# A change to a kernel

A Trainium2 kernel in raw Bass. Each change is traced through the code before it is run; then its result is given, and at the end why.

## The kernel

This version passes the check below. Parts that the changes do not touch are left out, as marked.

~~~python
from contextlib import ExitStack
import numpy as np
import concourse.bass as bass
from concourse import mybir
F = mybir.dt.float32
FR = mybir.dt.float32r
ALU = mybir.AluOpType
ACT = mybir.ActivationFunctionType
AX = mybir.AxisListType
NT, NC, D = 32, 8, 256
NG = 3 * NC
EPS = 1e-5
# ... lines 13 to 21 left out
def plan():
# ... lines 23 to 30 left out
    def tail(g, last, nxt, fill):
# ... lines 32 to 60 left out
        if g is not None:
            o.extend([("ht", g, 0), ("ht", g, 1)])
        on_()
        if last is not None:
            o.append(("ln2n", last))
        if nxt is not None:
            o.extend([("kt", nxt, 0), ("kt", nxt, 1)])
        while fill:
            more()
    def second_norm(g, t):
        if g // NC < 2:
            steps = {2: [("ln2g", g, 0), ("ln2g", g, 1)]}
        else:
            steps = {0: [("xl", g), ("fxg", g, 0)], 1: [("fx", g, 0)], 2: [("fxg", g, 1), ("fx", g, 1), ("xst", g)],
                     4: [("fln", g)], 5: [("fn", g, 0), ("fn", g, 1)], 7: [("fm", g, 0)]}
# ... lines 76 to 127 stand in the diff
        return ([piece(l, "w1", 0) + piece(l, "w1", 2), piece(l, "w1", 1) + piece(l, "w2", 0)],
                [piece(l, "w1", 3) + piece(l, "w2", 1), piece(l, "w2", 2), piece(l, "w2", 3)])
    o.extend([("consts",), ("pin", 0), ("wmod", 0), ("silu",), ("cst2",)])
    o.extend([("pst", 0), ("mod", 0), ("pn", 0), ("pm", 0)])
    weights(0, "wq")
    o.extend([("xt", 0, 0), ("xt", 0, 1), ("rows", 0)])
    weights(0, "wk")
    o.append(("rowv", 0))
    weights(0, "wv")
    o.extend([("xb", 0), ("wmod", 1), ("wmod", 2), ("pin", 1), ("cin",)])
    tail(None, None, 0, [[("pst", 1), ("pn", 1), ("mod", 1)], [("pm", 1), ("mod", 2)], piece(0, "wo", 0)])
    for g in range(NG):
        l, c = divmod(g, NC)
        nxt = g + 1 if g + 1 < NG else None
# ... lines 142 to 151 left out
        if g == 0:
            ahead[3] += [("rows", 1), ("rowv", 1)]
        if c == NC - 1 and l < 2:
            ahead = [piece(l + 1, nm, 0) for nm in ("wq", "wk", "wv")]
            later = [piece(l + 1, "wo", 0)]
        if c == NC - 1 and l == 2:
            ahead = [piece(3, "wqkv", p) for p in range(3)]
        if c == 1 and l == 1:
            later[1] += [("rows", 2), ("rowv", 2)]
        if l == 1 and c in (2, 3):
            ahead = [[("mod2", 3 * c - 4, h)] for h in (0, 1)]
        units(g, g - 1 if g else None, g - 2 if g > 1 else None, nxt, ahead)
# ... lines 164 to 177 stand in the diff
              10: [("fm", g - 1, 0), ("fm", g - 1, 1)], 12: [("fxg", g, 0)], 13: [("fx", g, 0)], 14: [("fxg", g, 1)],
              15: [("fx", g, 1), ("xst", g)], 17: [("fln", g)], 18: [("fn", g, 0)], 19: [("fn", g, 1)], 20: [("fm", g, 0), ("fm", g, 1)]}
    for l in range(2):
        o.append(("table", l))
        attention(o, l, behind, early)
        if l == 0:
            o.append(("rowsB", 1))
        hidden(o, l)
        behind = {1: [("fe", 0, NC - 1, 0), ("fe", 0, NC - 1, 1)]}
    o.append(("end",))
    return o
ROUND = {
    "PE": [("bx", None, 3), ("bs", 0, 0), ("bw", 1, -1), ("bt", 0, 1), ("bq", None, 2), ("bw", 2, -1), ("bs", 1, 0),
# ... lines 191 to 204 left out
def attention(o, l, behind, early):
    first, last = NT * l, NT * l + NT - 1
# ... lines 207 to 252 left out
        for hb in range(6):
# ... lines 254 to 265 left out
        for hb in range(6):
# ... lines 267 to 275 left out
        for hb in range(6):
# ... lines 277 to 311 left out
EVENTS = {
    "cin": ["cin"], "silu": ["mod_x", "mod_s"], "mod": ["mod_pe", "mod_b"], "mod2": ["mod2"],
    "rows": ["om"], "pst": ["p_ag", "p_rs"], "pn": ["p_n"], "pm": ["p_m0", "p_m1"],
    "xt": ["xt_pe", "xt_hi", "xt_lo"], "xb": ["xb"], "proj": ["proj_pe", "proj"], "feat": ["feat_pe", "feat"],
    "vp": ["vp_pe", "vp"], "kt": ["kt_pe", "kt"], "scan": ["scan", "qz"], "den": ["den_pe", "den"], "rec": ["rec"],
# ... lines 317 to 323 stand in the diff
    "bqa": ["bq_a"], "bqv": ["bq_v"], "br0": ["br0"], "brot": ["brot"], "bkk": ["bk_pe"], "bka": ["bk_a"], "bkv": ["bk_s"], "bl": ["bl"],
    "bn": ["bk_n"], "bkr": ["bk_v"], "bv": ["bv_pe"], "bva": ["bv"], "bt": ["bt_pe"], "bqt": ["bt_q"], "bkt": ["bt_k"],
    "bs": ["bs_pe"], "sx": ["sm_x"], "bias": ["sm_v"], "se": ["sm_a"], "rp": ["rden"], "bp": ["bp"], "bw": ["bw_pe"], "bwa": ["bw_a"],
    "bwv": ["bw_v"], "bm": ["bm_pe"], "bo": ["bo_a"], "bol": ["bo_v"], "bwo": ["bwo_pe"], "bwx": ["bwo"],
    "fg": ["fg"], "fxb": ["fxb"], "fnn": ["fnn"], "ft": ["ft_pe"], "fth": ["ft_hi"], "ftl": ["ft_lo"], "fgate": ["fgate_pe"],
    "fgl": ["gelu"], "fup": ["fup_pe"], "fgg": ["fgg"], "frh": ["frh"], "flo": ["flo"], "fdn": ["fdn_pe"], "fe": ["fe"], "fo": ["fo"],
# ... lines 330 to 336 stand in the diff
    return out
def build(nc, ctx, ins, out):
    order = plan()
    count, nth = {}, {}
    staged = [tuple(key) for kind, *key in order if kind == "wstage"]
    assert staged == [tuple(key) for kind, *key in order if kind == "wload"]
    def lo_by_vector(*piece):
        return staged.index(piece) % 2 == 0
# ... lines 345 to 348 left out
    S = {ev: ctx.enter_context(nc.semaphore("s_" + ev)) for ev in count}
    def on(ev, *key):
        return S[ev], nth[(ev, *key)]
    def semaphore(name):
        return ctx.enter_context(nc.semaphore("s_" + name))
    def sb(name, shape, dt=F):
        return ctx.enter_context(nc.sbuf_tensor(name, shape, dt))
# ... lines 356 to 358 left out
    R = sb("R", [128, 6, 512], FR)
    G = sb("G", [128, 25, 512])
    VT = sb("VT", [128, 1600])
# ... lines 362 to 365 left out
    CST = sb("CST", [128, 5, 128])
# ... lines 367 to 376 left out
    PS = ctx.enter_context(nc.psum_tensor("PS", [128, 8, 512], F))
    V = VT[:, 0:1536].rearrange("p (t e) -> p t e", t=4)
# ... lines 379 to 381 left out
    IDN, BM, HM, CM, SG = (CST[:, i, :] for i in range(5))
# ... lines 383 to 386 left out
    def FK(m):
        return G[:, 6 + m, :]
# ... lines 389 to 392 left out
    def AW(n):
        return G[:, 12 + n % 4, :]
    def Z(g, i):
        return G[:, 16 + 2 * (g % 2) + i, :]
    def HF(n):
        return G[:, 20 + n % 2, :]
# ... lines 399 to 422 left out
    def GG(n):
        return G[:, 6 + n % 3, :]
    def XO(c, i):
        return G[:, 9 + 2 * (c % 2) + i, :]
# ... lines 427 to 430 left out
    bank, held = {}, {}
    TAKES = {"xt": "xt_lo", "proj": "proj", "feat": "feat", "vp": "vp", "kt": "kt", "pairs": "mask", "den": "den",
             "wo": "wo", "ht": "ht_lo", "up": "relu",
             "bx": "bx_lo", "bq": "bq_v", "bkk": "bk_n", "bv": "bv", "bt": None, "bs": "sm_a", "bw": None,
             "bwo": "bwo",
             "ft": "ft_lo", "fgate": "gelu", "fup": "fgg"}
    ring, former, at = [4, 5, 6, 7], {}, 0
# ... lines 438 to 443 stand in the diff
            former[3] = ("att", *key)
        if kind == "bol":
# ... lines 446 to 456 stand in the diff
            else:
                b = fixed if q is None else fixed[q]
            place = (kind, *key) if q is None else (kind, *key, q)
            bank[place] = b
            held[place] = former.get(b)
            former[b] = (taken, key[0], 2 * key[1] + q) if kind == "bs" else (taken, key[0]) if kind == "bt" else (taken, *key)
    def P(kind, *key):
        return PS[:, bank[(kind, *key)], :]
    def given_back(kind, *key):
        return on(*held[(kind, *key)])
    def has_former(kind, *key):
        return held[(kind, *key)] is not None
# ... lines 469 to 472 left out
    s_rows = semaphore("rows")
# ... lines 474 to 510 left out
        for at, n, q, _ in w_src(ph, nm, p):
# ... lines 512 to 540 left out
    def bcast(ap, n):
        return ap.unsqueeze(1).broadcast_to([128, n, ap.shape[1]])
    def inner(ap, n):
        return ap.unsqueeze(2).broadcast_to([128, ap.shape[1], n])
    def pair(ap):
        return ap.rearrange("p (t d) -> p t d", t=2)
# ... lines 547 to 574 left out
    def hb_at(n):
        return divmod(n, 8)
    def fhb_at(n):
        lc, hb = divmod(n, 6)
# ... lines 579 to 583 left out
        if kind in ("pst", "ln1", "ln2", "fln", "frs"):
# ... lines 585 to 592 left out
    def tensor(e):
        def mm(o, l, r, start):
            return e.matmul(o, l, r, start=start, stop=True, skip_group_check=True)
# ... lines 596 to 603 left out
        def bank_free(*step):
            if has_former(*step):
                e.wait_ge(*given_back(*step))
# ... lines 607 to 609 left out
        def mod(j):
# ... lines 611 to 613 left out
            else:
                e.wait_ge(*on("mod_b", j - 1))
# ... lines 616 to 619 left out
        def xt(g, k):
# ... lines 621 to 641 left out
        def feat(g, i):
# ... lines 643 to 650 left out
            mm(P("feat", g, i), HM, SQ(i), False).then_inc(S["feat_pe"], 1)
        def vp(g, i):
            if g % NC == 0:
                weights_ready(g // NC, "wv")
            bank_free("vp", g, i)
            p = P("vp", g, i)
# ... lines 657 to 661 left out
        def kt(g, i):
            e.wait_ge(*on("feat", g, 3))
            bank_free("kt", g, i)
            p = P("kt", g, i)
            for j in range(2):
                for m in range(2):
                    t = tr(p[:, D * j + 128 * m:D * j + 128 * m + 128], FK(m)[:, 128 * (2 * i + j):128 * (2 * i + j) + 128])
# ... lines 669 to 681 stand in the diff
        def half_free(g, j):
            if j % 2 == 0:
                if g or j:
                    e.wait_ge(*on("att", *half_before(g, j // 2)))
        def inter(g, j):
# ... lines 687 to 689 left out
            for m in range(2):
                mm(num(m, j), SBD[:, tile % 2, m, :], FQ(m, 0)[:, 128 * j:128 * j + 128], j % 2 == 0 and m == 0)
        def sums(g, t):
            j = t // 2
            tile = 4 * g + j
            if t % 4 == 0:
                if tile % 16 == 0:
# ... lines 697 to 709 stand in the diff
            if j % 2 == 0:
                e.wait_ge(*on("kt", g, j // 2))
                e.wait_ge(*on("vp", g, j // 2))
            if tile % 16:
                e.wait_ge(*on("sbd", *tile_before(g, j)))
            elif tile:
                e.wait_ge(*on("sbd", *divmod(tile - 2, 4)))
            for m in range(2):
                t = mm(PS[:, 2, 128 * m:128 * m + 128].rearrange("p (q a d) -> p q a d", q=4, a=2),
                       tile_of(QF, j)[:, 128 * m:128 * m + 128], V5[:, j, 4 * m:4 * m + 4, 0:3:2, :], tile % 16 == 0 and m == 0)
            t.then_inc(S["state_pe"], 1)
        def den(g, i):
            e.wait_ge(*on("qz", g, 1))
            bank_free("den", g, i)
# ... lines 724 to 726 left out
        def wo(g, i):
# ... lines 728 to 737 left out
        def ht(g, i):
            e.wait_ge(*on("ln1g", g, i))
# ... lines 740 to 744 left out
        def up(g, hb):
            if hb == 0:
                e.wait_ge(*on("ht_lo", g, 1))
            if g % NC == 0 and hb % 4 == 0:
                for p in (hb // 4, 2 + hb // 4):
                    for what in piece_ready(g // NC, "w1", p):
                        e.wait_ge(*what)
            bank_free("up", g, hb)
            for k in range(2):
                t = mm3(P("up", g, hb), wt("w1", 1024 * k + 128 * hb, 128), turned(g % 2, k, 0, 512), k == 0)
            t.then_inc(S["up_pe"], 1)
        def dn(g, hb):
            if hb == 0:
                if g:
# ... lines 759 to 764 stand in the diff
            e.wait_ge(*lo_event(g, hb))
            r = 2 * (n_hb(g, hb) % 3)
            for j in range(4):
                t = mm3(PS[:, j // 2, D * (j % 2):D * (j % 2) + D], (R[:, r, 128 * j:128 * j + 128], R[:, r + 1, 128 * j:128 * j + 128]),
                        wt("w2", 256 * hb, 256), hb == 0 and j % 2 == 0)
            t.then_inc(S["dn_pe"], 1)
        def bx(u):
# ... lines 772 to 805 left out
        def bt(u, i):
            e.wait_ge(*(on("brot", u, i)))
# ... lines 808 to 812 left out
        def bs(u, n):
# ... lines 814 to 818 left out
            for i in range(2):
                hp = 128 * (2 * n + i)
                for kb in range(0 if u % 16 else 1, 2):
                    for par in range(2):
                        rows = slice(64 * par, 64 * par + 64)
# ... lines 824 to 907 left out
    def scalar(e):
# ... lines 909 to 916 left out
        def turn_hi(step, key, slot, pe, hi):
            return e.copy(TH[:, slot, key[-1], 0:512], P(step, *key)).then_inc(S[hi], 1)
        def xt(g, k):
            e.wait_ge(*on("xt_pe", g, k))
            if g > 1 and k == 0:
                e.wait_ge(*on("up_pe", g - 2, 7))
# ... lines 923 to 936 left out
        def feat(g, i):
# ... lines 938 to 947 left out
            else:
                af(FK(m), p, ACT.Exp, bias=BLN).then_inc(S["feat"], 1)
        def kt(g, i):
            e.wait_ge(*on("kt_pe", g, i))
            e.wait_ge(*on("feat_pe", g, 3))
            e.copy(QF(i), P("kt", g, i)).then_inc(S["kt"], 1)
# ... lines 954 to 958 left out
        def att(g, i):
            e.wait_ge(*on("att", g, i))
            if i == 0:
                e.wait_ge(*on("vp_pe", g, 1))
            e.copy(TH[:, g % 2, :, 256 * i:256 * i + 256], pair(REC)).then_inc(S["at_hi"], 1)
        def ht(g, i):
            e.wait_ge(*on("ht_pe", g, i))
            e.wait_ge(*on("wo_pe", g, 1))
            e.copy(TH[:, g % 2, :, 256 * i:256 * i + 256], pair(P("ht", g, i))).then_inc(S["ht_hi"], 1)
        def up(g, hb):
            n = n_hb(g, hb)
            e.wait_ge(*on("up_pe", g, hb))
# ... lines 971 to 976 stand in the diff
                e.wait_ge(*on("bv_pe", u - 4))
            if u % NT >= 3:
                e.wait_ge(*on("bx_lo", u - 3))
            if u == NT:
                e.wait_ge(*on("fup_pe", 0, NC - 2, 5))
            a = 1 + SUB * (u % 4)
            e.copy(TH[:, 0, :, a:a + 128], P("bx", u)[:, 0:256].rearrange("p (k n) -> p k n", k=2)).then_inc(S["bx_hi"], 1)
        def bqa(u):
# ... lines 985 to 987 left out
            e.copy(QS(0), P("bq", u))
            if u % NT:
                e.wait_ge(*on("brot", u - 1, 0))
            af(SQB(0), P("bq", u), ACT.Square).then_inc(S["bq_a"], 1)
        def bka(u):
            e.wait_ge(*on("bk_pe", u))
            if u % NT:
                e.wait_ge(*on("brot", u - 1, 1))
            af(SQB(1), P("bkk", u), ACT.Square).then_inc(S["bk_a"], 1)
        def bl(u):
# ... lines 998 to 1005 left out
            af(s[:, 48:64], s[:, 16:32], ACT.Copy, scale=3.0).then_inc(S["bl"], 1)
        def bva(u):
# ... lines 1008 to 1012 left out
            e.copy(VB(u), P("bv", u)).then_inc(S["bv"], 1)
        def bqt(u):
# ... lines 1015 to 1017 left out
            e.copy(QT(u), P("bt", u, 0)).then_inc(S["bt_q"], 1)
        def bkt(u):
# ... lines 1020 to 1022 left out
            e.copy(KT(u), P("bt", u, 1)).then_inc(S["bt_k"], 1)
        def se(u, q):
# ... lines 1025 to 1028 left out
            if u == 0 and q:
                e.wait_ge(*on("zdone", NG - 2, 1))
# ... lines 1031 to 1037 left out
        def bwa(u, q):
# ... lines 1039 to 1041 left out
            if u % 16:
                e.copy(PT(q), P("bw", u, q)).then_inc(S["bw_a"], 1)
            else:
                e.copy(pair(PT(q))[:, :, 128:256], pair(P("bw", u, q))[:, :, 128:256]).then_inc(S["bw_a"], 1)
        def bo(u):
# ... lines 1047 to 1049 left out
            e.copy(R[:, 2 * (u % 3), :], PS[:, 7, :]).then_inc(S["bo_a"], 1)
        def fth(l, c, k):
# ... lines 1052 to 1056 left out
            e.copy(TH[:, c % 2, k, 0:512], P("ft", l, c, k)).then_inc(S["ft_hi"], 1)
# ... lines 1058 to 1065 left out
        def frh(l, c, hb):
# ... lines 1067 to 1070 left out
            e.copy(R[:, 2 * (n % 3), :], GG(n)).then_inc(S["frh"], 1)
# ... lines 1072 to 1076 left out
    def vector(e):
# ... lines 1078 to 1084 left out
        def tt(o, a, b, op):
            return e.tensor_tensor(o, a, b, op)
# ... lines 1087 to 1145 left out
        def mod(j):
# ... lines 1147 to 1155 left out
            i.then_inc(S["mod_b"], 1)
        def mod2(k, h):
            r = MOD[:, :, D * k:D * k + D]
            sg, ab = pair(PB(0)), pair(PB(1))
            if h == 0:
                e.wait_ge(*(on("p_m0", NC - 1) if k == 2 else on("mod2", 2, 1)))
                ts(sg, r, 0.0, 2.0, ALU.is_ge, ALU.mult)
                stt(ab, r, -1.0, r, ALU.mult, ALU.max).then_inc(S["mod2"], 1)
            else:
# ... lines 1165 to 1167 left out
                stt(r, sg, -1.0, ab, ALU.add, ALU.mult).then_inc(S["mod2"], 1)
# ... lines 1169 to 1175 left out
        def pm(c):
            b = c // 4
            e.wait_ge(*on("mod_b", 0))
# ... lines 1179 to 1181 left out
            tt(xpair(c, 1), pair(PB(1)), bcast(MOD[:, b, 0:D], 2), ALU.add).then_inc(S["p_m1"], 1)
# ... lines 1183 to 1186 left out
        def xt(g, k):
            turn_lo("xt", (g, k), g % 2, "xt_hi", "xt_lo")
        def ht(g, i):
            e.wait_ge(*on("ht_hi", g, i))
            cols = slice(256 * i, 256 * i + 256)
            tt(TL[:, g % 2, :, cols], pair(P("ht", g, i)), TH[:, g % 2, :, cols].bitcast(F), ALU.subtract).then_inc(S["ht_lo"], 1)
        def vp(g, i):
# ... lines 1194 to 1204 left out
            t.then_inc(S["vp"], 1)
        def scan(g, m):
            e.wait_ge(*on("feat", g, 2 + m))
            if g % 4:
                e.wait_ge(*on("scan", g - 1, m))
            n = mark(e.tensor_tensor_scan(SQ(m), ONE.broadcast_to([128, 512]), FK(m), CAR[:, m:m + 1] if g % 4 else 0.0,
                                          ALU.mult, ALU.add))
            e.wait_ge(own_v, n)
            e.tensor_copy(CAR[:, m:m + 1], SQ(m)[:, 511:512]).then_inc(S["scan"], 1)
        def rec(g, i, q):
            if q == 0:
                e.wait_ge(*on("den", g, i))
            c = REC[:, 128 * q:128 * q + 128]
            e.reciprocal(c, c).then_inc(S["rec"], 1)
        def pairs(g, t):
            e.wait_ge(*on("pairs_pe", g, t))
# ... lines 1221 to 1228 stand in the diff
            e.wait_ge(*on("sums_pe", g, 4 * i + 3))
            tt(REC, PS[:, 3, :], REC, ALU.mult).then_inc(S["att"], 1)
        def atl(g, i):
            e.wait_ge(*on("at_hi", g, i))
            cols = slice(256 * i, 256 * i + 256)
            tt(TL[:, g % 2, :, cols], pair(REC), TH[:, g % 2, :, cols].bitcast(F), ALU.subtract).then_inc(S["at_lo"], 1)
        def state(g, j):
            new = (4 * g + j + 1) % 2
            e.wait_ge(*on("state_pe", g, j))
            tt(SBD[:, new, :, :], pair(PS[:, 2, 0:256]), bcast(BM, 2), ALU.mult).then_inc(S["sbd"], 1)
        def wo(g, i):
            e.wait_ge(*on("wo_pe", g, i))
            e.wait_ge(*on("xb", g))
            if g >= 2 and i == 0:
                e.wait_ge(*on("zdone", g - 2, 1))
            tt(pair(Z(g, i)), pair(P("wo", g, i)), xpair(g % NC, i), ALU.add).then_inc(S["wo"], 1)
        def ztiles(g):
            return [[tile_of(lambda i: Z(g, i), j)] for j in range(4)]
        def ln1(g, i):
            e.wait_ge(*on("wo", g, i))
            stats(ztiles(g)[2 * i:2 * i + 2], ln_slot("ln1", (g, i)), "ln1_ag")
        def ln1n(g, i):
# ... lines 1251 to 1263 stand in the diff
        def fin(g, i):
            e.wait_ge(*on("dn_pe", g, 7))
            e.wait_ge(*on("hb2", g))
            tt(Z(g, i), PS[:, i, :], Z(g, i), ALU.add).then_inc(S["fin"], 1)
        def ln2(g):
            e.wait_ge(*on("fin", g, 1))
            stats(ztiles(g), ln_slot("ln2", (g,)), "ln2_ag")
        def ln2n(g):
            e.wait_ge(*on("ln2_rs", g))
            scaled(ztiles(g), ztiles(g), mv("ln2", g)).then_inc(S["ln2n"], 1)
        def fln(g):
            e.wait_ge(*on("zdone", g, 1))
            stats([[tile_of(PB, j)] for j in range(4)], ln_slot("fln", (g,)), "fln_ag")
# ... lines 1277 to 1283 left out
        def fn(g, i):
            c, js = g % NC, (2 * i, 2 * i + 1)
            e.wait_ge(*on("fln_rs", g))
            scaled([[tile_of(PB, j)] for j in js], [[X[:, 4 * c + j, :]] for j in js], mv("fln", g)[2 * i:2 * i + 2]).then_inc(S["fn"], 1)
        def fm(g, i):
# ... lines 1289 to 1294 left out
            tt(xpair(c, i), xpair(c, i), bcast(MOD[:, b, 3 * D:4 * D], 2), ALU.add).then_inc(S["fm1"], 1)
        def bxl(u):
# ... lines 1297 to 1310 left out
        def bqv(u):
# ... lines 1312 to 1316 left out
            tt(heads(SQB(0)), heads(P("bq", u)), bcast(TB[:, u % 3, 0:64], 8), ALU.mult).then_inc(S["bq_v"], 1)
        def bkv(u):
# ... lines 1319 to 1322 left out
            tt(s[:, 0:16], s[:, 0:16], TINY.broadcast_to([128, 16]), ALU.max).then_inc(S["bk_s"], 1)
        def bn(u):
            s = SM[:, u % 4, :]
            y, t = s[:, 16:32], s[:, 32:48]
            e.wait_ge(*on("bl", u))
# ... lines 1328 to 1338 left out
            tt(heads(QS(1)), heads(P("bkk", u)), inner(s[:, 24:32], 64), ALU.mult).then_inc(S["bk_n"], 1)
        def bkr(u):
            e.wait_ge(*on("bk_n", u))
            e.wait_ge(*on("tab", u))
            tt(heads(SQB(1)), heads(QS(1)), bcast(TB[:, u % 3, 128:192], 8), ALU.mult).then_inc(S["bk_v"], 1)
# ... lines 1344 to 1354 left out
        def bias(u, n):
            s, h = SM[:, u % 4, :], 4 * n
            e.wait_ge(*on("sm_x", u, n))
            tt(s[:, 40 + h:44 + h], s[:, 32 + h:36 + h], s[:, h:h + 4], ALU.mult).then_inc(S["sm_v"], 1)
        def bwv(u, q):
# ... lines 1360 to 1364 left out
            else:
                e.tensor_copy(pair(PT(q))[:, :, 128:256], pair(P("bw", u, q))[:, :, 128:256]).then_inc(S["bw_v"], 1)
# ... lines 1367 to 1370 left out
        def bol(u):
            r = 2 * (u % 3)
            e.wait_ge(*on("bo_a", u))
            tt(R[:, r + 1, :], PS[:, 7, :], R[:, r, :].bitcast(F), ALU.subtract).then_inc(S["bo_v"], 1)
# ... lines 1375 to 1387 left out
        def fgg(l, c, hb):
# ... lines 1389 to 1391 left out
            stt(GG(n), P("fup", l, c, hb), BC[:, (l + 1) % 2, hb:hb + 1], GG(n), ALU.add, ALU.mult).then_inc(S["fgg"], 1)
        def flo(l, c, hb):
            n = n_fhb(l, c, hb)
            r = 2 * (n % 3)
            e.wait_ge(*on("frh", l, c, hb))
            tt(R[:, r + 1, :], GG(n), R[:, r, :].bitcast(F), ALU.subtract).then_inc(S["flo"], 1)
        def fe(l, c, i):
            e.wait_ge(*on("fdn_pe", l, c, 5))
# ... lines 1400 to 1406 stand in the diff
    def gpsimd(e):
        own = [0]
        def mark(i):
            own[0] += 1
            i.then_inc(own_p, 1)
            return own[0]
        def tt(o, a, b, op):
            return e.tensor_tensor(o, a, b, op)
        def cin():
            e.memset(ZR, 0.0).then_inc(S["cin"], 1)
        def rows(l):
# ... lines 1418 to 1421 left out
            tt(om, SG.rearrange("p (a f) -> p a f", f=8), bcast(OMT[:, l % 2, :], 16), ALU.mult).then_inc(S["om"], 1)
        def rowsB(l):
            b1 = BC[:, (l + 1) % 2, :]
            if l == 0:
                e.wait_ge(*on("relu", 2 * NC - 1, 7))
            else:
                e.wait_ge(*on("relu", NG - 1, 7))
# ... lines 1429 to 1437 left out
        def rsqrt(kind, key, ag, rs, tiles=4):
# ... lines 1439 to 1444 left out
            tt(r, r, MHALF.broadcast_to([128, tiles]), ALU.pow).then_inc(S[rs], 1)
# ... lines 1446 to 1449 left out
        def pm(c):
            b = c // 4
            e.wait_ge(*on("mod_b", 0))
# ... lines 1453 to 1455 left out
            tt(xpair(c, 0), pair(PB(0)), bcast(MOD[:, b, 0:D], 2), ALU.add).then_inc(S["p_m0"], 1)
        def xb(g):
# ... lines 1458 to 1463 left out
            t.then_inc(S["xb"], 1)
        def scan(g, m):
            e.wait_ge(*on("scan", g, m))
            tt(SQ(m), SQ(m), FQ(m, 0), ALU.mult).then_inc(S["qz"], 1)
        def ln1(g, i):
            rsqrt("ln1", (g, i), "ln1_ag", "ln1_rs", 2)
        def gain(q, a, b):
            n = mark(tt(q, q, bcast(a, 2), ALU.mult))
            e.wait_ge(own_p, n)
            return tt(q, q, bcast(b, 2), ALU.add)
        def ln1g(g, i):
            L = g // NC % 2
            e.wait_ge(*on("ln1n", g, i))
            gain(pair(Z(g, i)), BB[:, L, 2, :], BB[:, L, 3, :]).then_inc(S["ln1g"], 1)
        def hb2(g):
            e.wait_ge(*on("ht_pe", g, 1))
# ... lines 1480 to 1486 stand in the diff
            r = 2 * (n % 3)
            e.wait_ge(*on("rh", g, hb))
            tt(R[:, r + 1, :], HF(n), R[:, r, :].bitcast(F), ALU.subtract).then_inc(S["lo_p"], 1)
        def ln2(g):
            rsqrt("ln2", (g,), "ln2_ag", "ln2_rs")
        def ln2g(g, i):
            L = g // NC % 2
            q = pair(Z(g, i))
            e.wait_ge(*on("ln2n", g))
            n = mark(tt(q, q, bcast(BB[:, L, 4, :], 2), ALU.mult))
            e.wait_ge(own_p, n)
            tt(xpair(g % NC, i), q, bcast(BB[:, L, 5, :], 2), ALU.add).then_inc(S["zdone"], 1)
        def fxg(g, i):
            L = g // NC % 2
            e.wait_ge(*on("ln2n", g))
            gain(pair(Z(g, i)), BB[:, L, 4, :], BB[:, L, 5, :]).then_inc(S["fxg"], 1)
        def fx(g, i):
            b = g % NC // 4
            q, o = pair(Z(g, i)), pair(PB(i))
            e.wait_ge(*on("fxg", g, i))
# ... lines 1507 to 1511 left out
        def fln(g):
            rsqrt("fln", (g,), "fln_ag", "fln_rs")
        def frs(l, c):
# ... lines 1515 to 1519 left out
            tt(a[:, 56:60], a[:, 56:60], MHALF.broadcast_to([128, 4]), ALU.pow).then_inc(S["frs"], 1)
        def fm(g, i):
# ... lines 1522 to 1526 left out
        def btab(u):
# ... lines 1528 to 1531 left out
            tt(t, t, QSB[:, u // NT, :], ALU.mult).then_inc(S["tab"], 1)
        def br0(u, i):
# ... lines 1534 to 1537 left out
            tt(o[:, :, 32:64], q[:, :, 0:32], bcast(TB[:, u % 3, T0 + 96:T0 + 128], 8), ALU.mult).then_inc(S["br0"], 1)
        def brot(u, i):
            e.wait_ge(*(on("bk_v", u) if i else on("bq_v", u)))
            e.wait_ge(*on("br0", u, i))
            tt(QS(i), SQB(i), T2(i), ALU.add).then_inc(S["brot"], 1)
        def bp(u, q):
# ... lines 1544 to 1546 left out
            tt(p, p, s[:, 56 + h:59 + h:2].unsqueeze(2).broadcast_to([128, 2, 256 - a0]), ALU.mult).then_inc(S["bp"], 1)
        def fg(l, c, k):
# ... lines 1549 to 1553 left out
            n = mark(tt(q, q, bcast(BB[:, L, 0, 128 * k:128 * k + 128], 4), ALU.mult))
            e.wait_ge(own_p, n)
            tt(q, q, bcast(BB[:, L, 1, 128 * k:128 * k + 128], 4), ALU.add).then_inc(S["fg"], 1)
        def fxb(l, c):
            e.wait_ge(*on("fnn", l, c, 1))
            for i in range(2):
                t = tt(xpair(c, i), xpair(c, i), bcast(BB[:, (l + 1) % 2, 2, :], 2), ALU.add)
            t.then_inc(S["fxb"], 1)
        def fo(l, c, i):
            b, q, o = c // 4, xpair(c, i), pair(XO(c, i))
            e.wait_ge(*on("fe", l, c, i))
            n = mark(tt(q, q, bcast(MOD[:, b, 5 * D:6 * D], 2), ALU.mult))
            e.wait_ge(s_xo[c % 2], 32 * (c // 2 + 1))
# ... lines 1567 to 1573 stand in the diff
            for b in range(2):
                e.dma_start(CT[:, 2 * b:2 * b + 2], ins["L0_c"][b].rearrange("(k p) -> p k", p=128),
                            allow_slow_non_contiguous=True).then_inc(s_c, 16)
            e.dma_start(COL[:, :], ins["k_col"]).then_inc(s_const[1], 16)
        def cst2():
            e.dma_start(CST[:, 0:1, :], ins["k_cst"][:, 0:1, :]).then_inc(s_const[0], 16)
# ... lines 1580 to 1590 left out
        def pin(c):
# ... lines 1592 to 1594 left out
            for i in range(2):
                e.dma_start(pair(PB(i)), x_d[4 * c + 2 * i:4 * c + 2 * i + 2].rearrange("t p d -> p t d")).then_inc(s_xin, 16)
        def rows(l):
            if l == 2:
                e.wait_ge(*on("relu", NC - 1, 7))
# ... lines 1600 to 1611 left out
        def rowv(l):
# ... lines 1613 to 1616 left out
            for i, nb in enumerate(("bv", "bo", "ln1_g", "ln1_b", "ln2_g", "ln2_b", "bf2")):
                e.dma_start(BB[:, l % 2, i, :], ins["L0_attn_" + nb][l:l + 1, :].broadcast_to([128, D])).then_inc(s_rowv, 16)
        def rowsB(l):
# ... lines 1620 to 1623 left out
            e.wait_ge(*(on("zdone", NG - 1, 1) if l else on("zdone", 2 * NC - 1, 1)))
            if l == 0:
                e.wait_ge(*on("sums_pe", NG - 1, 7))
                e.wait_ge(*on("state_pe", NG - 1, 2))
            for i, nm in enumerate(("q", "k")):
                v = ins[f"L0_ffn_{nm}_scale"][l:l + 1, :]
                for a, b, n in ((0, 0, 64), (64, 32, 32), (96, 0, 32)):
                    e.dma_start(QSB[:, l, 128 * i + a:128 * i + a + n], v[:, b:b + n].broadcast_to([128, n])).then_inc(s, 16)
            for i, nm in enumerate(("ln_g", "ln_b", "b2")):
                e.dma_start(BB[:, L, i, :], ins["L0_ffn_" + nm][l:l + 1, :].broadcast_to([128, D])).then_inc(s, 16)
# ... lines 1634 to 1651 left out
        def xl(g):
# ... lines 1653 to 1658 left out
            for i in range(2):
                e.dma_start(pair(PB(i)), x_d[4 * c + 2 * i:4 * c + 2 * i + 2].rearrange("t p d -> p t d")).then_inc(s_xin, 16)
        def xst(g):
            c = g % NC
            for i in range(2):
                e.wait_ge(*on("zdone", g, i))
                e.dma_start(xp_d[4 * c + 2 * i:4 * c + 2 * i + 2].rearrange("t p d -> p t d"), pair(PB(i))).then_inc(s_xp, 16)
        def btin(u):
            if u < 3:
                e.wait_ge(*on("sums_pe", NG - 1, 7))
            else:
                e.wait_ge(*on("brot", u - 3, 0))
                e.wait_ge(*on("brot", u - 3, 1))
# ... lines 1672 to 1677 left out
        def fs(l, c):
            if c == 0 and l == 0:
                e.wait_ge(s_zrow, 64)
                e.wait_ge(*on("fn", NG - 1, 1))
# ... lines 1682 to 1694 left out
        def fxl(l, c):
# ... lines 1696 to 1699 left out
            for i in range(2):
                e.dma_start(pair(XO(c, i)), xp_d[4 * c + 2 * i:4 * c + 2 * i + 2].rearrange("t p d -> p t d")).then_inc(s_xo[c % 2], 16)
        def fos(l, c, i):
            e.wait_ge(*on("fo", l, c, i))
            e.dma_start(out_d[4 * c + 2 * i:4 * c + 2 * i + 2].rearrange("t p d -> p t d"), pair(XO(c, i))).then_inc(s_out[c % 2], 16)
# ... lines 1705 to 1735 left out
def constants():
# ... lines 1737 to 1742 left out
    odd = (i // 16) % 2 == 1
    col = np.stack([np.full(128, ln, f), np.where(odd, f(NEG), ln), np.where(odd, ln, f(NEG)), np.full(128, -0.5, f),
                    np.ones(128, f), np.full(128, 1e-6, f), np.full(128, 1e-24, f)], axis=1).astype(f)
    before = np.where(i[None, :] >= i[:, None], 0.0, NEG).astype(f)
    same = np.where(i[None, :] <= i[:, None], 0.0, NEG).astype(f)
    mask = np.concatenate([before, same], axis=1)
# ... lines 1749 to 1755 left out
    two = lambda a: np.concatenate([a, a], axis=1)
# ... lines 1757 to 1776 left out
~~~

## The check

Each version is built for the chip and then run in the instruction-level simulator with its race detector on. The run must end, and the outputs must be finite and agree with the reference within bounds. A version can fail by a data race, a semaphore race, a deadlock, NaN or inf, wrong values, a read of memory that it has not written, or a refusal by the build. The simulator fills memory that was never written with NaN and refuses most reads of bytes that still belong to an earlier tile.

## Change 1, to the kernel above

~~~diff
--- before.py
+++ after.py
@@ -76,52 +76,50 @@
         o.extend(steps.get(t, []))
     def units(g, ffn, last, nxt, fill):
         fill = list(fill)
-        pieces = []
+        first, second = [None] * 8, [None] * 8
         if ffn is not None:
-            pieces = [("up", ffn, 0), ("up", ffn, 1), ("up", ffn, 2)]
-            for hb in range(3, 8):
-                pieces += [("dn", ffn, hb - 3), ("up", ffn, hb)]
-            pieces += [("dn", ffn, 5), ("dn", ffn, 6), ("dn", ffn, 7)]
-        def piece():
-            if pieces:
-                o.append(pieces.pop(0))
-        def weigh(t):
+            first = [("up", ffn, 0)] + [("dn", ffn, t) for t in range(7)]
+            second = [("up", ffn, t + 1) for t in range(7)] + [("dn", ffn, 7)]
+        for t in range(8):
             j = t // 2
+            o.append(("pairs", g, t))
+            if t > 1 and ffn is not None and t % 2 == 0:
+                o.append(("upl", ffn, t))
+            if ffn is not None and 0 < t and t % 2:
+                o.append(("upl", ffn, t))
+            if t and ffn is not None:
+                o.append(first[t])
+            if t == 7 and nxt is not None:
+                o.extend([("xt", nxt, 0), ("xt", nxt, 1), ("xb", nxt)])
+            if t % 2 == 0 and (4 * g + j) % 16 != 15:
+                o.append(("state", g, j))
             if t % 2 == 0 and (4 * g + j) % 16:
                 o.append(("inter", g, j))
-            o.append(("sums", g, t))
-            if t % 4 == 3:
-                o.append(("att", g, t // 4))
-        for t in range(8):
-            o.append(("pairs", g, t))
-            if t == 7 and nxt is not None:
-                o.extend([("xt", nxt, 0), ("xt", nxt, 1), ("xb", nxt)])
-            piece()
+            if t == 0 and ffn is not None:
+                o.extend([first[0], ("upl", ffn, 0)])
             if t in (1, 5):
                 o.append(("den", g, t // 4))
             if t == 5:
                 o.append(("atl", g, 0))
-            if t % 2 == 0 and (4 * g + t // 2) % 16 != 15:
-                o.append(("state", g, t // 2))
             if t == 6:
                 o.extend([("wo", g, 0), ("ln1", g, 0)])
             if t == 7:
                 o.extend([("ln1n", g, 0), ("ln1g", g, 0)])
             if t in (2, 3, 6, 7):
                 o.extend([("rec", g, t // 4, 2 * (t % 2)), ("rec", g, t // 4, 2 * (t % 2) + 1)])
-            piece()
-            if t:
-                weigh(t - 1)
             if last is not None:
                 second_norm(last, t)
             if t == 5 and ffn is not None:
                 o.append(("hb2", ffn))
+            if second[t]:
+                o.append(second[t])
+            o.append(("sums", g, t))
+            if t % 4 == 3:
+                o.append(("att", g, t // 4))
             if t % 2 and fill:
                 o.extend(fill.pop(0))
         while fill:
             o.extend(fill.pop(0))
-        o.extend(pieces)
-        weigh(7)
     def piece(*key):
         return [("wstage", *key), ("wload", *key)]
     def hidden_weights(l):
@@ -164,14 +162,14 @@
         if nxt is not None:
             tail(g, g - 1 if g else None, nxt, later)
     g = NG - 1
-    up, dn = [("up", g, hb) for hb in range(8)], [("dn", g, hb) for hb in range(8)]
+    up, dn = [[("up", g, hb), ("upl", g, hb)] for hb in range(8)], [("dn", g, hb) for hb in range(8)]
     early = [("bx", 0), ("bxa", 0), ("bxl", 0), ("atl", g, 1), ("rowsB", 0), ("btin", 0), ("btin", 1), ("btin", 2), ("xl", g - 1),
              ("wo", g, 1), ("ln1", g, 1), *piece(3, "wqkv", 3), ("bq", 0), ("bqa", 0), ("ht", g, 0), ("ln1n", g, 1), ("ln1g", g, 1),
              ("bkk", 0), ("bka", 0), ("fin", g - 1, 0), ("fin", g - 1, 1), ("fm", g - 2, 1), ("bx", 1), ("bxa", 1), ("ht", g, 1),
              ("wstage", 3, "wqkv", 4), ("wstage", 3, "wqkv", 5),
-             ("ln2", g - 1), ("btab", 0), up[0], ("bqv", 0), ("bxl", 1), up[1], ("bkv", 0), ("ln2n", g - 1),
-             ("br0", 0, 0), ("brot", 0, 0), up[2], ("bl", 0), dn[0], ("fxg", g - 1, 0), ("bn", 0), up[3], dn[1], ("br0", 0, 1), ("bkr", 0),
-             up[4], dn[2], ("brot", 0, 1), ("fx", g - 1, 0), up[5], dn[3], ("hb2", g), up[6], dn[4], up[7], ("fxg", g - 1, 1), ("fx", g - 1, 1),
+             ("ln2", g - 1), ("btab", 0), *up[0], ("bqv", 0), ("bxl", 1), *up[1], ("bkv", 0), ("ln2n", g - 1),
+             ("br0", 0, 0), ("brot", 0, 0), *up[2], ("bl", 0), dn[0], ("fxg", g - 1, 0), ("bn", 0), *up[3], dn[1], ("br0", 0, 1), ("bkr", 0),
+             *up[4], dn[2], ("brot", 0, 1), ("fx", g - 1, 0), *up[5], dn[3], ("hb2", g), *up[6], dn[4], *up[7], ("fxg", g - 1, 1), ("fx", g - 1, 1),
              ("xst", g - 1), dn[5], ("wload", 3, "wqkv", 4), ("wload", 3, "wqkv", 5), dn[6], dn[7], ("fin", g, 0), ("fin", g, 1)]
     o.extend(early)
     behind = {5: [("ln2", g)], 6: [("ln2n", g)], 7: [("fln", g - 1)], 8: [("fn", g - 1, 0)], 9: [("fn", g - 1, 1), ("xl", g)],
@@ -317,7 +315,7 @@
     "pairs": ["pairs_pe", "mask"], "sums": ["sums_pe"], "att": ["att", "at_hi"], "atl": ["at_lo"],
     "state": ["state_pe", "sbd"], "wo": ["wo_pe", "wo"],
     "ln1": ["ln1_ag", "ln1_rs"], "ln1n": ["ln1n"], "ln1g": ["ln1g"], "ht": ["ht_pe", "ht_hi", "ht_lo"], "hb2": ["hb2"],
-    "up": ["up_pe", "relu", "rh"], "dn": ["dn_pe"], "fin": ["fin"], "ln2": ["ln2_ag", "ln2_rs"], "ln2n": ["ln2n"],
+    "up": ["up_pe", "relu", "rh"], "upl": [], "dn": ["dn_pe"], "fin": ["fin"], "ln2": ["ln2_ag", "ln2_rs"], "ln2n": ["ln2n"],
     "ln2g": ["zdone"], "fxg": ["fxg"], "fx": ["zdone"], "fln": ["fln_ag", "fln_rs"], "fn": ["fn"],
     "fst": ["fst"], "frs": ["frs"],
     "bx": ["bx_pe"], "bxa": ["bx_hi"], "bxl": ["bx_lo"], "btab": ["tab"], "bq": ["bq_pe"],
@@ -330,7 +328,7 @@
 }
 def events_of(kind, key):
     out = list(EVENTS.get(kind, ()))
-    if kind == "up":
+    if kind == "upl":
         out.append("lo_v" if low_half_on_vector(key[1]) else "lo_p")
     if kind == "fm":
         out.append("fm1" if key[1] else "fm0")
@@ -438,6 +436,8 @@
     for kind, *key in order:
         if kind == "fin":
             former[key[1]] = ("fin", *key)
+        if kind == "mod":
+            former[0] = former[1] = ("mod_b", *key)
         if kind == "state" and (4 * key[0] + key[1]) % 16 != 15:
             former[2] = ("sbd", *key)
         if kind == "att":
@@ -446,11 +446,20 @@
             former[7] = ("bo_v", *key)
         if kind == "fe":
             former[2 * (key[1] % 2) + key[2]] = ("fe", *key)
+        if (kind, *key) == ("bx", 0):
+            ring, at = [4, 7, 2], 0
+        if kind == "bx" and key[0]:
+            ring, at = [4, 5, 6, 7], 0
         if kind not in TAKES:
             continue
         taken = TAKES[kind] or ("bt_" + "qk"[key[1]] if kind == "bt" else "bw_" + "va"[key[1] % 2])
         fixed = BANKS.get((kind, key[1]) if kind in ("bs", "bt", "bw") else kind)
-        for q in ((0, 1) if kind in ("pairs", "bs") else (None,)):
+        if kind == "pairs":
+            at += at % 2
+            spare = 4 + at % 4
+            fixed = (4, 5, 6, 7) if key[1] else (0, 1, spare, spare + 1)
+            at += 0 if key[1] else 2
+        for q in (range(4) if kind == "pairs" else (0, 1) if kind == "bs" else (None,)):
             if fixed is None:
                 b = ring[at % len(ring)]
                 at += 1
@@ -669,13 +678,13 @@
             t.then_inc(S["kt_pe"], 1)
         def pairs(g, t):
             j, cols = t // 2, slice(128 * (t // 2), 128 * (t // 2) + 128)
-            bank_free("pairs", g, t, 0)
-            bank_free("pairs", g, t, 1)
-            for m in range(2):
-                for q in range(2):
-                    s = 32 * (2 * (t % 2) + q)
-                    i = mm(pair(P("pairs", g, t, q))[:, m, :].rearrange("p (h i) -> p h i", h=2), FK(m)[s:s + 32, cols],
-                           G[s:s + 32, 3 * m + 1:3 * m + 3, cols], m == 0)
+            m = t % 2
+            for s in range(4):
+                bank_free("pairs", g, t, s)
+            for s in range(4):
+                rows = slice(32 * s, 32 * s + 32)
+                i = mm(P("pairs", g, t, s)[:, 0:256].rearrange("p (h i) -> p h i", h=2), FK(m)[rows, cols],
+                       G[rows, 3 * m + 1:3 * m + 3, cols], True)
             i.then_inc(S["pairs_pe"], 1)
         def num(m, j):
             return PS[:, 3, 256 * m + 128 * (j % 2):256 * m + 128 * (j % 2) + 128]
@@ -697,13 +706,12 @@
                     half_free(g, j)
                 e.wait_ge(*on("vp", g, j // 2))
             e.wait_ge(*on("mask", g, t))
-            for m in range(2):
-                for odd in range(2):
-                    for q in range(2):
-                        s = 2 * (t % 2) + q
-                        a, w = 256 * m + 128 * odd, 48 * (4 * m + s) + 16 * odd
-                        i = mm(num(m, j)[32 * s:32 * s + 32, :], V[:, j, w:w + 32], AW(2 * t + q)[:, a:a + 128],
-                               tile % 16 == 0 and m == 0 and odd == 0)
+            m = t % 2
+            for odd in range(2):
+                for s in range(4):
+                    a, w = 256 * (s % 2) + 128 * odd, 48 * (4 * m + s) + 16 * odd
+                    i = mm(num(m, j)[32 * s:32 * s + 32, :], V[:, j, w:w + 32], AW(2 * t + s // 2)[:, a:a + 128],
+                           tile % 16 == 0 and m == 0 and odd == 0)
             i.then_inc(S["sums_pe"], 1)
         def state(g, j):
             tile = 4 * g + j
@@ -759,6 +767,8 @@
                     e.wait_ge(*on("fin", g - 1, 1))
                 else:
                     e.wait_ge(*on("mod_b", 2))
+                if g + 1 < NG:
+                    e.wait_ge(*on("mask", g + 1, 0))
             if g % NC == 0 and hb % 2 == 0:
                 for what in piece_ready(g // NC, "w2", hb // 2):
                     e.wait_ge(*what)
@@ -971,6 +981,10 @@
             if n >= 2:
                 e.wait_ge(*lo_event(*hb_at(n - 2)))
             af(HF(n), P("up", g, hb), ACT.Relu, bias=BC[:, g // NC % 2, 4 + hb:5 + hb]).then_inc(S["relu"], 1)
+            if n >= 3:
+                e.wait_ge(*on("dn_pe", *hb_at(n - 3)))
+            e.wait_ge(*on("relu", g, hb))
+            e.copy(R[:, 2 * (n % 3), :], HF(n)).then_inc(S["rh"], 1)
         def bxa(u):
             e.wait_ge(*on("bx_pe", u))
             if u % NT >= 4:
@@ -1221,8 +1235,10 @@
             if 8 * g + t >= 2:
                 e.wait_ge(*on("sums_pe", *divmod(8 * g + t - 2, 8)))
             for q in range(2):
-                i = tt(AW(2 * t + q).rearrange("p (z i) -> p z i", z=4), P("pairs", g, t, q).rearrange("p (z i) -> p z i", z=4),
-                       bcast(CM, 4), ALU.mult)
+                b = bank[("pairs", g, t, 2 * q)]
+                i = tt(AW(2 * t + q).rearrange("p (b h i) -> p b h i", b=2, h=2),
+                       PS[:, b:b + 2, 0:256].rearrange("p b (h i) -> p b h i", h=2),
+                       bcast(CM, 2).unsqueeze(1).broadcast_to([128, 2, 2, 128]), ALU.mult)
             i.then_inc(S["mask"], 1)
         def att(g, i):
             e.wait_ge(*on("rec", g, i, 3))
@@ -1251,13 +1267,9 @@
             e.wait_ge(*on("ln1_rs", g, i))
             z = ztiles(g)[2 * i:2 * i + 2]
             scaled(z, z, mv("ln1", g, i)).then_inc(S["ln1n"], 1)
-        def up(g, hb):
+        def upl(g, hb):
             n = n_hb(g, hb)
             r = 2 * (n % 3)
-            e.wait_ge(*on("relu", g, hb))
-            if n >= 3:
-                e.wait_ge(*on("dn_pe", *hb_at(n - 3)))
-            e.tensor_copy(R[:, r, :], HF(n)).then_inc(S["rh"], 1)
             if low_half_on_vector(hb):
                 e.wait_ge(*on("rh", g, hb))
                 tt(R[:, r + 1, :], HF(n), R[:, r, :].bitcast(F), ALU.subtract).then_inc(S["lo_v"], 1)
@@ -1400,7 +1412,7 @@
             e.wait_ge(*on("fxb", l, c))
             tt(xpair(c, i), pair(PS[:, 2 * (c % 2) + i, :]), xpair(c, i), ALU.add).then_inc(S["fe"], 1)
         walk({"consts": consts, "wload": wload, "silu": silu, "mod": mod, "mod2": mod2, "pst": pst, "pn": pn, "pm": pm, "xt": xt,
-              "ht": ht, "vp": vp, "scan": scan, "rec": rec, "pairs": pairs, "att": att, "atl": atl, "state": state, "wo": wo, "ln1": ln1, "ln1n": ln1n, "up": up,
+              "ht": ht, "vp": vp, "scan": scan, "rec": rec, "pairs": pairs, "att": att, "atl": atl, "state": state, "wo": wo, "ln1": ln1, "ln1n": ln1n, "upl": upl,
               "fin": fin, "ln2": ln2, "ln2n": ln2n, "fln": fln, "fn": fn, "fm": fm, "bxl": bxl, "bqv": bqv, "bkv": bkv, "bn": bn,
               "bkr": bkr, "sx": sx, "bias": bias, "bwv": bwv, "rp": rp, "bol": bol, "bwx": bwx, "fst": fst, "fnn": fnn, "ftl": ftl, "fgg": fgg,
               "flo": flo, "fe": fe})
@@ -1480,7 +1492,7 @@
             for i in range(2):
                 t = tt(pair(Z(g, i)), pair(Z(g, i)), bcast(BB[:, g // NC % 2, 6, :], 2), ALU.add)
             t.then_inc(S["hb2"], 1)
-        def up(g, hb):
+        def upl(g, hb):
             if low_half_on_vector(hb):
                 return
             n = n_hb(g, hb)
@@ -1567,7 +1579,7 @@
             e.wait_ge(own_p, n)
             tt(o, o, q, ALU.add).then_inc(S["fo"], 1)
         walk({"cin": cin, "rows": rows, "rowsB": rowsB, "wload": wload, "pst": pst, "pm": pm, "xb": xb, "scan": scan, "ln1": ln1,
-              "ln1g": ln1g, "hb2": hb2, "up": up, "ln2": ln2, "ln2g": ln2g, "fxg": fxg, "fx": fx, "fln": fln, "fm": fm, "btab": btab, "br0": br0, "brot": brot,
+              "ln1g": ln1g, "hb2": hb2, "upl": upl, "ln2": ln2, "ln2g": ln2g, "fxg": fxg, "fx": fx, "fln": fln, "fm": fm, "btab": btab, "br0": br0, "brot": brot,
               "bp": bp, "fg": fg, "frs": frs, "fxb": fxb, "fo": fo})
     def sync(e):
         def consts():
~~~

### Trace

1. Hunks in order.
- `units`: `pairs`, `state`, `inter`, `sums` and the `up`/`dn` pieces are reordered, and a new step `upl` appears.
- `early`: each `up` becomes `up, upl`.
- `EVENTS`/`events_of`: `lo_v`/`lo_p` now belong to `upl`.
- Bank planner: `mod` becomes former of banks 0 and 1; the ring is `[4, 7, 2]` from `bx 0` and `[4, 5, 6, 7]` from `bx 1`; `pairs` takes four banks.
- PE `pairs`, `sums`: m = t % 2, one bank per row tile.
- PE `dn`: waits on `mask(g+1, 0)`.
- Scalar `up`: gains the `rh` copy into R. Vector `up` becomes `upl`.
- Vector `pairs`: a mask over two banks. GpSimd: a rename.

2. `units` by hand for ffn = f.
- t=0: pairs 0, state 0, inter 0, up 0, upl 0, up 1, sums 0.
- t=1: pairs 1, upl 1, dn 0, den 0, up 2, sums 1.
- t=4: pairs 4, upl 4, dn 3, state 2, inter 2, up 5, sums 4, att not yet.
- t=7: pairs 7, upl 7, dn 6, next xt, dn 7, sums 7, att 1.
Every `upl` 0..7 appears once, in order, and `upl hb` precedes `dn hb`. The old list placed up 0, up 1 at t=0, up 2, dn 0 at t=1, and so on to dn 6, dn 7 at t=7. Each piece therefore stays in its old trip, so weight fills keep their position relative to `up`/`dn` by trip.

3. Does `state` before `inter` break SBD? Vector `state` for tile n writes `SBD[(n+1) % 2]`, the slot that `inter` n-1 read. That `inter` sits two trips earlier on PE, and vector waits `state_pe`. The Trainium skill's TensorE page states that matmuls complete in program order, so the increment covers that read. `inter` n reads the other slot, which `state` waited for through `sbd`.

4. Bank 3 accumulation. For tile % 16 == 0, `sums(0)` has m=0: odd=0 starts each 32-partition quadrant s, odd=1 adds in the same columns. `sums(1)`, m=1, goes to columns 256.. whose bits are clear, so it overwrites first and then adds. Tile 1's `inter` has no start and overwrites columns 128.. and 384... For an even j with `inter`, m=0 starts, m=1 overwrites, then sums add. The start never comes after partial sums of the half, and `half_free` waits the earlier `att`. Numbers agree.

5. Are the AW indices still the right heads? Bank s holds head pair 4m+s, 256 columns. The mask writes `AW(2t+q)` with b = s % 2, giving offset 256b + 128h. `sums` reads `AW(2t + s // 2)` at `256 * (s % 2) + 128 * odd` with V column `48 * (4m+s) + 16 * odd`. These match. AW has four slots, two per t, and the mask waits `sums_pe` of t-2, which precedes.

6. Operands of the mask: output, PSUM input and broadcast CM are all [128, 2, 2, 128], three free dims, with one PSUM tensor input. Reading several banks in one instruction is supported. Bank pairs are adjacent: (4,5), (6,7), or (0,1) with spare 4 or 6, because `at += at % 2` makes `at` even. PE writes 256 columns into each, all that is read.

7. Could row tiles collide? The PSUM page forbids different row tiles writing one bank together. Now s=0..3 have four distinct banks, and the next `pairs` using a bank waits the earlier mask through `bank_free`. Start=True clears only its own bank.

8. Banks 0, 1 at t=0. For g=0 the former is `mod_b 2`; the earlier `dn` wait on the same event fits those banks. For g=1 it is `mask(0,0)`. For g≥2, `dn(g-2)` ran in units(g-1); its `fin` lies in left-out `tail` lines, but `former[key[1]] = ("fin", *key)` supplies the wait if it comes earlier, as `dn`'s own `fin` wait needs. `dn(g,0)` then waits `mask(g+1, 0)`, whose `pairs` is one trip earlier, so no cycle.

9. The removed vector `up`: its waits were `relu` and `dn_pe(n-3)`. Scalar now waits `dn_pe(n-3)` and its own `relu` before the copy. Vector and GpSimd `upl` wait `rh`, so the low half also inherits the `dn_pe` wait. HF(n % 2) is overwritten after `lo_event(n-2)`, which follows `rh` n-2. `dn` waits `lo_event`, covering both halves. `rh` is incremented by scalar alone.

10. Can the scalar stall? up 3 at t=2 needs dn 0 from t=1; up 7 at t=6 needs dn 4 from t=5. In `early`, up 3 follows dn 0 and up 7 follows dn 4. up 1 and up 2 need the previous group's dn. PE `pairs(t+1)` waits relu of the latest `up`, whose waits all lie earlier.

11. The `early` ring. Does an `up` wait on a consumer placed later? `bn 0` follows up 2. After `bkk`, the steps ht 1, up 0, up 1, up 2 used four successive ring banks in the passing order, so a `bkk` in 4..7 would have stalled there too; it must therefore be fixed elsewhere by `BANKS`. With `bx` on the ring, bx 1 → 4, ht → 5, up 0 → 6, up 1 → 7, up 2 → 4, after `bxl 1`. With `bx` fixed, ht → 4, up 0 → 5. Neither hits `bk_n` in 4..7. Bank 2 is free after `sbd(23, 2)`, which `former[2]` holds. Whether ht 0 meets `bq` in bank 2 depends on `BANKS`, left out; nothing printed shows a conflict.

12. Other moved reads: REC is refilled by `den 1` at t=5, after `att 0` at t=3; `wo 0` at t=6 follows `atl 0` at t=5; next `xt` waits `up_pe(·, 7)`, now at t=6. All lie earlier in the order.

13. Weighing: no printed line yields a race, stale read or cycle. The riskiest new access is `pairs(g, 0)` in banks 0 and 1, closed by `bank_free` on `fin` and by `e.wait_ge(*on("mask", g + 1, 0))` in `dn`. The remaining doubt is the ring at `bx 0`, where a wrong choice would stall. A pass is forecast.

Verdict before the run: it passes the check (chance of passing: 70 in 100).

### Result

The version passed the check.

## Why change 1 passed

A near version failed with a data race:

~~~text
PsumBankConflict: PSUM bank conflict (core 0): PE WRITE(PS) and the earlier PE WRITE(PS) both use PSUM bank 6, partitions 0-31, and nothing orders them: the earlier instruction is PE instruction #85 and engine PE is only synchronized with PE instructions through #76. PSUM collision: two Tensor Engine matmuls from different row tiles (stationary operands at SBUF partitions 0 and 64, tiling mode 32x128) write the same PSUM bank quadrant (partitions 0-127 and 0-127) without ordering. The PE array runs different row tiles of one tiling mode concurrently; on trn2 this is NRT error 1004 (PSUM_COLLISION) at 4 or more fp32 columns per matmul and silently wrong sums at 1-2 columns.
[cut]
~~~

From that version to this one (the hunks that bear on the fault; 12 others are left out):

~~~diff
--- before.py
+++ after.py
@@ -447,9 +447,18 @@
         if kind == "fe":
             former[2 * (key[1] % 2) + key[2]] = ("fe", *key)
+        if (kind, *key) == ("bx", 0):
+            ring, at = [4, 7, 2], 0
+        if kind == "bx" and key[0]:
+            ring, at = [4, 5, 6, 7], 0
         if kind not in TAKES:
             continue
         taken = TAKES[kind] or ("bt_" + "qk"[key[1]] if kind == "bt" else "bw_" + "va"[key[1] % 2])
         fixed = BANKS.get((kind, key[1]) if kind in ("bs", "bt", "bw") else kind)
-        for q in ((0, 1) if kind in ("pairs", "bs") else (None,)):
+        if kind == "pairs":
+            at += at % 2
+            spare = 4 + at % 4
+            fixed = (4, 5, 6, 7) if key[1] else (0, 1, spare, spare + 1)
+            at += 0 if key[1] else 2
+        for q in (range(4) if kind == "pairs" else (0, 1) if kind == "bs" else (None,)):
             if fixed is None:
                 b = ring[at % len(ring)]
@@ -670,11 +679,11 @@
         def pairs(g, t):
             j, cols = t // 2, slice(128 * (t // 2), 128 * (t // 2) + 128)
-            bank_free("pairs", g, t, 0)
-            bank_free("pairs", g, t, 1)
             m = t % 2
             for s in range(4):
+                bank_free("pairs", g, t, s)
+            for s in range(4):
                 rows = slice(32 * s, 32 * s + 32)
-                i = mm(pair(P("pairs", g, t, s % 2))[:, s // 2, :].rearrange("p (h i) -> p h i", h=2), FK(m)[rows, cols],
-                       G[rows, 3 * m + 1:3 * m + 3, cols], s < 2)
+                i = mm(P("pairs", g, t, s)[:, 0:256].rearrange("p (h i) -> p h i", h=2), FK(m)[rows, cols],
+                       G[rows, 3 * m + 1:3 * m + 3, cols], True)
             i.then_inc(S["pairs_pe"], 1)
         def num(m, j):
@@ -701,6 +710,6 @@
             for odd in range(2):
                 for s in range(4):
-                    a, w = 256 * (s // 2) + 128 * odd, 48 * (4 * m + s) + 16 * odd
-                    i = mm(num(m, j)[32 * s:32 * s + 32, :], V[:, j, w:w + 32], AW(2 * t + s % 2)[:, a:a + 128],
+                    a, w = 256 * (s % 2) + 128 * odd, 48 * (4 * m + s) + 16 * odd
+                    i = mm(num(m, j)[32 * s:32 * s + 32, :], V[:, j, w:w + 32], AW(2 * t + s // 2)[:, a:a + 128],
                            tile % 16 == 0 and m == 0 and odd == 0)
             i.then_inc(S["sums_pe"], 1)
@@ -1221,6 +1236,8 @@
                 e.wait_ge(*on("sums_pe", *divmod(8 * g + t - 2, 8)))
             for q in range(2):
-                i = tt(AW(2 * t + q).rearrange("p (z i) -> p z i", z=4), P("pairs", g, t, q).rearrange("p (z i) -> p z i", z=4),
-                       bcast(CM, 4), ALU.mult)
+                b = bank[("pairs", g, t, 2 * q)]
+                i = tt(AW(2 * t + q).rearrange("p (b h i) -> p b h i", b=2, h=2),
+                       PS[:, b:b + 2, 0:256].rearrange("p b (h i) -> p b h i", h=2),
+                       bcast(CM, 2).unsqueeze(1).broadcast_to([128, 2, 2, 128]), ALU.mult)
             i.then_inc(S["mask"], 1)
         def att(g, i):
~~~

The risky place is `pairs`. Each trip issues four matmuls whose operands start at SBUF partitions 0, 32, 64 and 96, four different row tiles, with no wait between them. The rule, stated by the message and by the Trainium skill's PSUM page, is that different row tiles may not write one PSUM bank at the same time; PE program order is not enough.

`mm(P("pairs", g, t, s)[:, 0:256]...` gives every `s` its own bank: the planner's `range(4)` with `(4, 5, 6, 7)` or `(0, 1, spare, spare + 1)`. `bank_free("pairs", g, t, s)` orders each bank behind its last reader.

The near version wrote `pair(P("pairs", g, t, s % 2))[:, s // 2, :]`. There s=0 and s=2 share a bank, as do s=1 and s=3. The message's stationary operands at partitions 0 and 64 in bank 6 fit s=0 and s=2. It names no step, so the pair is likely rather than stated. Disjoint columns did not help, since the conflict is per bank and quadrant.

The kernel before the change also wrote twice into each bank, but with `s = 32 * (2 * (t % 2) + q)` and bank `q`. Both values of `m` used one row tile per bank. The mask's `PS[:, b:b + 2, 0:256]` and the `s % 2`, `s // 2` indices of `sums` follow the new layout.

The trace in hindsight. The forecast was right, and step 7 decided it: four distinct banks for s=0..3, with the earlier mask waited for. Recounted were the piece order, the SBD slots, the AW offsets, the spare bank 4 or 6, and the `dn` waits. Step 11 leans on `BANKS` and step 8 on the `tail` lines, both left out. The pass settles the doubt about a stall from the ring at `bx 0` for the simulator; it shows nothing about the chip. Step 13 ranked banks 0 and 1 as the riskiest access, whereas the near run broke on row tiles sharing a bank, which step 7 had closed.

To carry over. When a change regroups matmuls whose operands start at different 32-partition rows, list the PSUM bank and quadrants of each row tile and check that no two unordered row tiles of one tiling mode share a bank and quadrant, even at disjoint columns.
